# Moving part of the edge scatter out of the third convolution into the shift network, with smaller per-chunk batches left behind

A Trainium2 kernel in raw Bass, reviewed for correctness before it was run.

## The reference

~~~python
import numpy as np
import jax
import jax.numpy as jnp
def _softmax(x, axis=-1):
    return jax.nn.softmax(x, axis=axis)
def _gelu(x):
    return jax.nn.gelu(x, approximate=True)
def _silu(x):
    return jax.nn.silu(x)
def _sigmoid(x):
    return jax.nn.sigmoid(x)
def _layernorm(x, axis=-1, eps=1e-05):
    m = jnp.mean(x, axis=axis, keepdims=True)
    v = jnp.var(x, axis=axis, keepdims=True)
    return (x - m) / jnp.sqrt(v + eps)
def _scatter_add(tgt, idx, src, axis=0):
    return tgt.at[idx].add(src)
def _segment_sum(src, seg, n):
    return jax.ops.segment_sum(src, seg, n)
kernel_name = 'mk_gnn_preln_d2_gnn_r16_f1004d'
def setup_inputs(seed: int=0):
    np.random.seed(seed)
    _w = jnp.asarray
    def _rec_inputs():
        import jax
        import jax.numpy as jnp
        _gk = jax.random.key(seed)
        x = 8.953e-05 + 1 * jax.random.normal(jax.random.fold_in(_gk, 1), (6250, 32), jnp.float32)
        src = jax.random.randint(jax.random.fold_in(_gk, 2), (200000,), 0, 6250, jnp.int32)
        dst = jax.random.randint(jax.random.fold_in(_gk, 3), (200000,), 0, 6250, jnp.int32)
        _o = jnp.argsort(dst, stable=True)
        src = src[_o]
        dst = dst[_o]
        edge_attr_3 = jax.random.uniform(jax.random.fold_in(_gk, 11), (200000, 3), jnp.float32, 0.0, 0.999998)
        edge_weight1 = jax.random.uniform(jax.random.fold_in(_gk, 13), (200000, 1), jnp.float32, 0.0, 1)
        return (x, src, dst, edge_attr_3, edge_weight1)
    x, src, dst, edge_attr_3, edge_weight1 = _rec_inputs()
    def _L0_gnn_setup():
        import jax, jax.numpy as jnp
        import numpy as np
        D = 3
        KS = 5
        K = KS ** D
        S = 2 ** D
        _COMBOS = np.array([[s >> d & 1 for d in range(D)] for s in range(S)], dtype=np.int32)
        _STRIDES = np.array([KS ** (D - 1 - d) for d in range(D)], dtype=np.int32)
        def spline_basis(pseudo):
            pos = pseudo * (KS - 1)
            i0 = jnp.clip(jnp.floor(pos), 0, KS - 2).astype(jnp.int32)
            frac = pos - i0
            combos = jnp.asarray(_COMBOS)
            basis = jnp.prod(jnp.where(combos[None] == 1, frac[:, None, :], 1.0 - frac[:, None, :]), axis=-1)
            idx = jnp.sum((i0[:, None, :] + combos[None]) * jnp.asarray(_STRIDES)[None, None, :], axis=-1)
            return (basis, idx)
        def spline_conv(x, row, col, basis, idx, W, b):
            N = x.shape[0]
            Fout = W.shape[2]
            z = jnp.einsum('ni,kio->nko', x, W).reshape(N * K, Fout)
            gathered = z[col[:, None] * K + idx]
            msg = jnp.einsum('es,eso->eo', basis, gathered)
            out = jax.ops.segment_sum(msg, row, num_segments=N)
            deg = jax.ops.segment_sum(jnp.ones_like(msg[:, 0]), row, num_segments=N)
            return out / jnp.maximum(deg, 1.0)[:, None] + b
        key = jax.random.key(seed)
        ks = jax.random.split(key, 13)
        N, E, Fin, Fout = (1250, 20000, 32, 32)
        def u(k, shape, size):
            bound = 1.0 / np.sqrt(size)
            return jax.random.uniform(k, shape, jnp.float32, -bound, bound)
        return dict(x=jax.random.normal(ks[0], (N, Fin), jnp.float32), edge_index=jax.random.randint(ks[1], (2, E), 0, N, dtype=jnp.int32), pseudo=jax.random.uniform(ks[2], (E, D), jnp.float32), stn1_w=u(ks[3], (K, 1, 64), 1 * S), stn1_b=u(ks[4], (64,), 1 * S), stn2_w=u(ks[5], (K, 64, 64), 64 * S), stn2_b=u(ks[6], (64,), 64 * S), stn3_w=u(ks[7], (64, 64), 64), stn3_b=u(ks[8], (64,), 64), stn4_w=u(ks[9], (64, 3), 64), stn4_b=u(ks[10], (3,), 64), conv_w=u(ks[11], (K, Fin, Fout), Fin * S), conv_b=u(ks[12], (Fout,), Fin * S))
    _L0_gnn_all = _L0_gnn_setup()
    _L0_gnn_in = {k: v for k, v in _L0_gnn_all.items() if k in ('stn1_w', 'stn1_b', 'stn2_w', 'stn2_b', 'stn3_w', 'stn3_b', 'stn4_w', 'stn4_b', 'conv_w', 'conv_b')}
    del _L0_gnn_all
    def _L1_gnn_setup():
        import jax, jax.numpy as jnp
        import numpy as np
        N = 3125
        E = 100000
        D = 32
        H = 32
        key = jax.random.key(seed)
        ks = jax.random.split(key, 12)
        inputs = jax.random.normal(ks[0], (N, D), dtype=jnp.float32)
        e = jax.random.uniform(ks[1], (E, 1), dtype=jnp.float32)
        edge_index = jax.random.randint(ks[2], (2, E), 0, N, dtype=jnp.int64)
        s = 0.05
        W1 = jax.random.normal(ks[3], (3 * D, H), dtype=jnp.float32) * s
        b1 = jnp.zeros((H,), dtype=jnp.float32)
        W2 = jax.random.normal(ks[4], (H, H), dtype=jnp.float32) * s
        b2 = jnp.zeros((H,), dtype=jnp.float32)
        W3 = jax.random.normal(ks[5], (H, H), dtype=jnp.float32) * s
        b3 = jnp.zeros((H,), dtype=jnp.float32)
        W4 = jax.random.normal(ks[6], (H, H), dtype=jnp.float32) * s
        b4 = jnp.zeros((H,), dtype=jnp.float32)
        return {'inputs': inputs, 'e': e, 'edge_index': edge_index, 'W1': W1, 'b1': b1, 'W2': W2, 'b2': b2, 'W3': W3, 'b3': b3, 'W4': W4, 'b4': b4}
    _L1_gnn_all = _L1_gnn_setup()
    _L1_gnn_in = {k: v for k, v in _L1_gnn_all.items() if k in ('W1', 'b1', 'W2', 'b2', 'W3', 'b3', 'W4', 'b4')}
    del _L1_gnn_all
    return {'x': x, 'src': src, 'dst': dst, 'edge_attr_3': edge_attr_3, 'edge_weight1': edge_weight1, 'L0_gnn_stn1_w': _L0_gnn_in['stn1_w'], 'L0_gnn_stn1_b': _L0_gnn_in['stn1_b'], 'L0_gnn_stn2_w': _L0_gnn_in['stn2_w'], 'L0_gnn_stn2_b': _L0_gnn_in['stn2_b'], 'L0_gnn_stn3_w': _L0_gnn_in['stn3_w'], 'L0_gnn_stn3_b': _L0_gnn_in['stn3_b'], 'L0_gnn_stn4_w': _L0_gnn_in['stn4_w'], 'L0_gnn_stn4_b': _L0_gnn_in['stn4_b'], 'L0_gnn_conv_w': _L0_gnn_in['conv_w'], 'L0_gnn_conv_b': _L0_gnn_in['conv_b'], 'L1_gnn_W1': _L1_gnn_in['W1'], 'L1_gnn_b1': _L1_gnn_in['b1'], 'L1_gnn_W2': _L1_gnn_in['W2'], 'L1_gnn_b2': _L1_gnn_in['b2'], 'L1_gnn_W3': _L1_gnn_in['W3'], 'L1_gnn_b3': _L1_gnn_in['b3'], 'L1_gnn_W4': _L1_gnn_in['W4'], 'L1_gnn_b4': _L1_gnn_in['b4']}
def reference(x, src, dst, edge_attr_3, edge_weight1, L0_gnn_stn1_w, L0_gnn_stn1_b, L0_gnn_stn2_w, L0_gnn_stn2_b, L0_gnn_stn3_w, L0_gnn_stn3_b, L0_gnn_stn4_w, L0_gnn_stn4_b, L0_gnn_conv_w, L0_gnn_conv_b, L1_gnn_W1, L1_gnn_b1, L1_gnn_W2, L1_gnn_b2, L1_gnn_W3, L1_gnn_b3, L1_gnn_W4, L1_gnn_b4):
    import jax
    import jax.numpy as jnp
    def _L0_gnn_ref(x, edge_index, pseudo, stn1_w, stn1_b, stn2_w, stn2_b, stn3_w, stn3_b, stn4_w, stn4_b, conv_w, conv_b):
        import jax, jax.numpy as jnp
        import numpy as np
        D = 3
        KS = 5
        K = KS ** D
        S = 2 ** D
        _COMBOS = np.array([[s >> d & 1 for d in range(D)] for s in range(S)], dtype=np.int32)
        _STRIDES = np.array([KS ** (D - 1 - d) for d in range(D)], dtype=np.int32)
        def spline_basis(pseudo):
            pos = pseudo * (KS - 1)
            i0 = jnp.clip(jnp.floor(pos), 0, KS - 2).astype(jnp.int32)
            frac = pos - i0
            combos = jnp.asarray(_COMBOS)
            basis = jnp.prod(jnp.where(combos[None] == 1, frac[:, None, :], 1.0 - frac[:, None, :]), axis=-1)
            idx = jnp.sum((i0[:, None, :] + combos[None]) * jnp.asarray(_STRIDES)[None, None, :], axis=-1)
            return (basis, idx)
        def spline_conv(x, row, col, basis, idx, W, b):
            N = x.shape[0]
            Fout = W.shape[2]
            z = jnp.einsum('ni,kio->nko', x, W).reshape(N * K, Fout)
            gathered = z[col[:, None] * K + idx]
            msg = jnp.einsum('es,eso->eo', basis, gathered)
            out = jax.ops.segment_sum(msg, row, num_segments=N)
            deg = jax.ops.segment_sum(jnp.ones_like(msg[:, 0]), row, num_segments=N)
            return out / jnp.maximum(deg, 1.0)[:, None] + b
        N = x.shape[0]
        row, col = (edge_index[0], edge_index[1])
        basis, idx = spline_basis(pseudo)
        h = jnp.ones((N, 1), x.dtype)
        h = jax.nn.elu(spline_conv(h, row, col, basis, idx, stn1_w, stn1_b))
        h = jax.nn.elu(spline_conv(h, row, col, basis, idx, stn2_w, stn2_b))
        h = jax.nn.elu(h @ stn3_w + stn3_b)
        t = h @ stn4_w + stn4_b
        new_pseudo = jnp.clip(pseudo + t[col] - t[row], 0.0, 1.0)
        basis2, idx2 = spline_basis(new_pseudo)
        return spline_conv(x, row, col, basis2, idx2, conv_w, conv_b)
    def _L1_gnn_ref(inputs, e, edge_index, W1, b1, W2, b2, W3, b3, W4, b4):
        import jax, jax.numpy as jnp
        import numpy as np
        N = 3125
        E = 100000
        D = 32
        H = 32
        x = inputs
        src = edge_index[0]
        dst = edge_index[1]
        ex1 = e * x[src]
        ex2 = e * x[dst]
        mi = jnp.zeros_like(x).at[dst].add(ex1)
        mo = jnp.zeros_like(x).at[src].add(ex2)
        h = jnp.concatenate([mi, mo, x], axis=1)
        h = jnp.tanh(h @ W1 + b1)
        h = jnp.tanh(h @ W2 + b2)
        h = jnp.tanh(h @ W3 + b3)
        return jnp.tanh(h @ W4 + b4)
    edge_index = jnp.stack([src, dst])
    h = jnp.maximum(_layernorm(x, axis=-1), 0.0)
    x = x + _L0_gnn_ref(h, edge_index, edge_attr_3, L0_gnn_stn1_w, L0_gnn_stn1_b, L0_gnn_stn2_w, L0_gnn_stn2_b, L0_gnn_stn3_w, L0_gnn_stn3_b, L0_gnn_stn4_w, L0_gnn_stn4_b, L0_gnn_conv_w, L0_gnn_conv_b)
    h = jnp.maximum(_layernorm(x, axis=-1), 0.0)
    x = x + _L1_gnn_ref(h, edge_weight1, edge_index, L1_gnn_W1, L1_gnn_b1, L1_gnn_W2, L1_gnn_b2, L1_gnn_W3, L1_gnn_b3, L1_gnn_W4, L1_gnn_b4)
    return x
_drawn_inputs = setup_inputs
def setup_inputs(seed=0):
    import zlib
    import numpy as np
    out = dict(_drawn_inputs(seed))
    spreads = {'L1_gnn_b1': (0.0, 2.0),
     'L1_gnn_b2': (0.0, 0.8),
     'L1_gnn_b3': (0.0, 0.34),
     'L1_gnn_b4': (0.0, 0.1)}
    factors = {'edge_attr_3': 4.112,
     'edge_weight1': 8.0,
     'L0_gnn_stn1_w': 8.0,
     'L0_gnn_stn1_b': 200.0,
     'L0_gnn_stn2_w': 8.0,
     'L0_gnn_stn2_b': 8.0,
     'L0_gnn_stn3_w': 8.0,
     'L0_gnn_stn3_b': 8.0,
     'L0_gnn_stn4_w': 8.0,
     'L0_gnn_stn4_b': 8.0,
     'L0_gnn_conv_w': 3.577,
     'L1_gnn_W1': 2.744,
     'L1_gnn_W2': 4.171,
     'L1_gnn_W3': 3.167}
    for name, (base, spread) in spreads.items():
        noise = np.random.default_rng([zlib.crc32(name.encode()), seed]).standard_normal(out[name].shape)
        drawn = base * np.exp(spread * noise) if base else spread * noise
        out[name] = jnp.asarray(drawn.astype(out[name].dtype))
    for name, factor in factors.items():
        out[name] = (out[name] * factor).astype(out[name].dtype)
    return out
~~~

## The kernel before

This version passed the check below.

Parts that the change does not touch are left out, as marked.

~~~python
from contextlib import ExitStack
import numpy as np
import concourse.bass as bass
from concourse import mybir
F32 = mybir.dt.float32
F16 = mybir.dt.float16
BF16 = mybir.dt.bfloat16
I32 = mybir.dt.int32
U32 = mybir.dt.uint32
ALU = mybir.AluOpType
ACT = mybir.ActivationFunctionType
AX = mybir.AxisListType.X
PE, DVE, ACTE, POOL = (mybir.EngineType.PE, mybir.EngineType.DVE, mybir.EngineType.Activation,
                       mybir.EngineType.Pool)
ds = bass.ds
P = 128
N, F, H = 6250, 32, 64
E = 200000
ET = -(-E // (P * 32)) * 32
FULL_E, REST_E = E // ET, E % ET
SRC_SB, DST_SB = 256, 256
SRC_SHIFT, DST_SHIFT = 8, 8
NA, ND = -(-N // SRC_SB), -(-N // DST_SB)
NBUCK = NA * ND
NBLK = -(-ND * DST_SB // (4 * P)) * 4
FULL_BLK, REST = N // P, N % P
KS, K3 = 5, 125
CH = 16
def chunks_for(buckets):
    tiles = (E + (P - 1) * buckets) // P
    return -(-tiles // CH)
NCHK_B = chunks_for(NBUCK)
NT = NCHK_B * CH
EDGE_W = 3
NQ = -(-NT // P)
NCOL = max(NQ, 4)
GSLOT = 16
GT = P // GSLOT
HI = N // 64 + 1
PAD_NODE = HI * 64 - 1
NCK = -(-(-(-(E + GSLOT * N) // GSLOT)) // (2 * P)) * 2
NTS = NCK * CH
ROW_W = 4
INFO_W = 3
BLOCK_E = P * CH
NSB = -(-E // BLOCK_E)
RANKS = NSB * BLOCK_E
NPAIRS = NCK // 2
BLANK_E = RANKS + GSLOT - E
STEP = 8
DEEP = 4
ND1 = NBLK * P // DST_SB + 1
HB = NBLK // 2
STEPS = ET // STEP
EARLY = STEPS // DEEP // 4 * DEEP
assert (STEPS - EARLY) // DEEP == NCK // DEEP and NCK % DEEP == 0
FAR = 6.5e7
PSUM_AT = 1 << 25
ROWS, COLS = HI + NA, 64 + ND1
assert ROWS <= P
EPS = 1e-5
assert PAD_NODE >> SRC_SHIFT == NA - 1
class Program:
    def __init__(self, nc):
        self.nc = nc
class NormBuffers:
    def __init__(self, mean, var, std, sq):
        self.mean, self.var, self.std, self.sq = mean, var, std, sq
class TableBuffers:
    def __init__(self, ones, t_i, hit):
        self.ones, self.t_i, self.hit = ones, t_i, hit
class Steps:
    def __init__(self, eng, sem, base=0, turns=None):
        self.eng, self.sem, self.base, self.n, self.turns = eng, sem, base, 0, turns
    def add(self, ins):
        ins.then_inc(self.sem, 1)
        self.n += 1
    def wait(self):
        self.eng.wait_ge(self.sem, self.base + self.n)
        if self.turns is not None:
            self.eng.sem_inc(self.turns, 1)
    def do(self, ins):
        self.add(ins)
        self.wait()
def load_values(nc, engine, ap, most):
# ... lines 86 to 88 left out
    return values
def held(pool, name, most):
    reg = pool.alloc_register(name)
    pool.reg_mov(reg, most)
# ... lines 93 to 111 left out
def program(nc, x, src, dst, attr, wt, stn1_w, stn1_b, stn2_w, stn2_b, stn3_w, stn3_b, stn4_w,
            stn4_b, conv_w, conv_b, W1, b1, W2, b2, W3, b3, W4, b4, out):
    root = ExitStack()
    with root:
        g = Program(nc=nc)
        def sb(name, shape, dt=F32, ctx=root):
            return ctx.enter_context(nc.sbuf_tensor(name, shape, dt))
        used = []
        def sem(name):
            used.append(nc.alloc_semaphore(name=name))
# ... lines 122 to 134 left out
        g.edges_b = nc.dram_tensor("edges_b", (P * NT, EDGE_W), F32).ap()
        g.ranked = nc.dram_tensor("edges_by_rank", (RANKS + GSLOT, ROW_W), F32).ap()
        g.dst_idx = nc.dram_tensor("dst_by_rank", (NSB, P, CH), U32).ap()
        g.near_ranked = nc.dram_tensor("near_by_rank", (RANKS, H + F), F32).ap()
        g.local_rows = nc.dram_tensor("local_rows", (2, NQ * P, P), F16).ap()
        g.edge_rows = nc.dram_tensor("edge_rows", (P * ET, EDGE_W), F32).ap()
        g.edge_idx = nc.dram_tensor("edge_idx", (P * ET,), U32).ap()
        g.bucket_ends = nc.dram_tensor("bucket_ends", (NBUCK,), F32).ap()
        g.tab_b = nc.dram_tensor("tab_b", (NQ * P, 2), I32).ap()
        g.tab_k = nc.dram_tensor("tab_by_kind", (2, NQ * P), I32).ap()
        g.hi_rows = nc.dram_tensor("hi_rows", (2, ET, P), F16).ap()
        g.degrees = nc.dram_tensor("degrees", (NBLK * P, 1), F32).ap()
        g.group_info = nc.dram_tensor("group_info", (NCK * P, INFO_W), F32).ap()
        g.h1_rows = nc.dram_tensor("h1_rows", (NBLK * P, H + F), F32).ap()
        g.near_h = nc.dram_tensor("near_h", (P * NTS, F), F32).ap()
        g.dst_rows = nc.dram_tensor("dst_rows", (NTS, P), F16).ap()
        g.t_rows = nc.dram_tensor("t_rows", (NBLK * P, 4), F32).ap()
# ... lines 152 to 164 left out
        g.node_in = sb("node_in_chunk", [P, NCK])
        g.group_n = sb("group_n", [P, NCK], U32)
        g.base = sb("base_block", [1, NCK], I32)
        g.edge_run, g.near_run = sb("edge_run_of_group", [P, 2, NPAIRS], U32), sb("near_run_of_group", [P, 2, NPAIRS], U32)
        g.left = sb("group_left", [P, 2, NPAIRS])
        with ExitStack() as c:
# ... lines 171 to 191 left out
        with ExitStack() as c:
            g.hparts = sb("hparts", [P, 2, NBLK, 3, F], BF16, c)
            g.edges = (g.edges[:, :, :].rearrange("p t w -> p (t w)")[:, 0:NT * EDGE_W]
                       .rearrange("p (t w) -> p t w", w=EDGE_W))
            g.table_b, g.table_k = sb("table_b", [1, NQ * P, 2], I32, c), sb("table_by_kind", [1, 2, NQ * P], I32, c)
            with ExitStack() as c1:
# ... lines 198 to 200 left out
def sort_edges(g, c, x, src, dst, attr, wt):
# ... lines 202 to 206 left out
    TWOS = STEP // 2
# ... lines 208 to 211 left out
    NTR = -(-ET // P)
    acc = c.enter_context(nc.psum_tensor("acc_s", [P, 2, 512], F32))
    ptr = c.enter_context(nc.psum_tensor("ptr_s", [P, 2, 512], F32))
    pg = c.enter_context(nc.psum_tensor("pg_s", [P, 2, 2, 512], F32))
    HALF = STEP // 2
# ... lines 217 to 236 left out
    attr_in, wt_in = sbl("attr_in", [P, ET, 3]), sbl("wt_in", [P, ET])
    edge = sbl("edge", [P, ET, EDGE_W])
    hi, sa = sbl("src_hi", [P, ET]), sbl("src_block", [P, ET])
    no_edge = sbl("no_edge", [P, NT // 8, EDGE_W])
    rows16 = sbl("rows16_hi", [P, 4, P], F16)
    s_src, s_dst, s_attr, s_wt = sem("s_src_loaded"), sem("s_dst_loaded"), sem("s_attr_loaded"), sem("s_wt_loaded")
# ... lines 243 to 246 left out
    PARTS = 1 + (REST_E > 0)
    FILLS = 16 * (8 + 1 + 2)
    with nc.Block() as block:
        @block.sync
        def _(sp):
            sp.wait_ge(s_zeroed, 1)
            for buf, flat, done in ((src_i, src, s_src), (dst_i, dst, s_dst)):
                sp.dma_start(buf[0:FULL_E, :],
                             flat[0:FULL_E * ET].rearrange("(p t) -> p t", p=FULL_E)).then_inc(done, 16)
                if REST_E:
                    sp.dma_start(buf[FULL_E:FULL_E + 1, 0:REST_E],
                                 flat[FULL_E * ET:E].rearrange("(o t) -> o t", o=1)).then_inc(done, 16)
            for buf, rows, done in ((attr_in[:, :, :], attr, s_attr), (wt_in[:, :].unsqueeze(2), wt, s_wt)):
                sp.dma_start(buf[0:FULL_E],
                             rows[0:FULL_E * ET, :].rearrange("(p t) k -> p t k", p=FULL_E)).then_inc(done, 16)
                if REST_E:
                    sp.dma_start(buf[FULL_E:FULL_E + 1, 0:REST_E],
                                 rows[FULL_E * ET:E, :].unsqueeze(0)).then_inc(done, 16)
            sp.dma_start(g.x[:, 0:FULL_BLK, :],
                         x[0:FULL_BLK * P, :].rearrange("(b p) f -> p b f", p=P)).then_inc(s_nodes, 16)
# ... lines 267 to 279 left out
            sp.wait_ge(s_cells, 1)
            sp.dma_start(g.edge_rows.rearrange("(p t) w -> p t w", p=P), edge[:, :, :]).then_inc(s_edge_out, 16)
        @block.gpsimd
        def _(pool):
# ... lines 284 to 385 left out
    with nc.Block() as block:
        @block.gpsimd
        def _(pool):
# ... lines 389 to 393 left out
            for q in range(64):
                pool.indirect_dma_start(g.group_info, bass.IndirectOffsetOnAxis(first_u[:, q:q + 1], 0),
                                        info[:, q, :], None, bounds_check=last_group,
                                        oob_is_err=False).then_inc(s_scat, 16)
            pool.wait_ge(s_scat, 64 * 16)
        @block.vector
# ... lines 400 to 554 left out
    LOOP = STEPS // DEEP
    def all_steps(eng, step):
        with eng.Fori(0, LOOP - 1) as i:
            for r in range(DEEP):
# ... lines 559 to 561 left out
    with nc.Block() as block:
        @block.sync
        def _(sp):
# ... lines 565 to 577 left out
            sp.wait_ge(s_idx_b, STEPS)
            sp.dma_start(g.edge_idx.rearrange("(p t) -> p t", p=P), idx_b[:, :]).then_inc(s_idx_out, 16)
            sp.wait_ge(s_idx_out, 16)
            sp.wait_ge(s_h_put, 16)
        @block.vector
        def _(dve):
# ... lines 584 to 604 left out
            def places(i, r):
# ... lines 606 to 620 left out
                st.do(dve.tensor_scalar(high_i[:, :], place_i[:, STEP:2 * STEP], 7, None, ALU.logical_shift_right))
                dve.wait_ge(s_sent[r], i * (STEP * 16) + 16)
                st.add(dve.tensor_copy(idx[:, r, :], place_i[:, 0:STEP]))
                st.do(dve.scalar_tensor_tensor(idx_b[:, ds(k * STEP, STEP)], low_i[:, :], float(NT), high_i[:, :],
# ... lines 625 to 627 left out
                assert st.n == 9
            def step(i, r, follows):
                if follows:
                    hots(i * DEEP + (r + 1), (r + 1) % 2, i * (DEEP // 2) + ((r + 1) // 2 + 1))
# ... lines 632 to 635 left out
        def _(act):
            def columns(k, half):
                act.wait_ge(s_row_free, k + 1)
                act.activation(ptr[:, half, 0:STEP], hi16[:, ds(k * STEP, STEP)], ACT.Copy)
                act.activation(ptr[:, half, STEP:2 * STEP], sa16[:, ds(k * STEP, STEP)], ACT.Copy).then_inc(s_column, 1)
            def step(i, r, follows):
                k, half = i * DEEP + r, r % 2
                if follows:
# ... lines 644 to 650 left out
                last.then_inc(s_table, 1)
                act.wait_ge(s_sent[r], i * (STEP * 16) + 16)
                act.activation(stage[:, r, :, :], row_of[:, ds(k * STEP, STEP), :], ACT.Copy).then_inc(s_stage, 1)
            columns(0, 0)
            all_steps(act, step)
        @block.tensor
        def _(pe):
            pe.sem_inc(s_gat, 2)
            pe.sem_inc(s_cnt, 1)
            pe.sem_inc(s_chosen, 2)
            def step(i, r, follows):
                k, half = i * DEEP + r, r % 2
                pe.wait_ge(s_table, k + 1)
# ... lines 664 to 677 left out
        def _(pool):
            g.open_sent(pool, s_sent)
            last_rank = held(pool, "last_rank", E - 1)
            def step(i, r, follows):
                k = i * DEEP + r
                pool.wait_ge(s_stage, k + 1)
                pool.wait_ge(s_idx, k + 1)
                pool.sem_inc(s_tick, 1)
                for q in range(STEP):
                    pool.indirect_dma_start(g.ranked, bass.IndirectOffsetOnAxis(idx[:, r, q:q + 1], 0),
                                            stage[:, r, q, :], None, bounds_check=last_rank,
                                            oob_is_err=False).then_inc(s_sent[r], 16)
            all_steps(pool, step)
            for r in range(DEEP):
                pool.wait_ge(s_sent[r], LOOP * STEP * 16 + 16)
    group_tables(g, c, ptr)
def group_tables(g, c, ptr):
# ... lines 695 to 697 left out
    NB = len(blocks)
    COL = NB * P + 1
# ... lines 700 to 712 left out
    LANES = 160
    top = lambda w, c0, n: ptr[0:1, 0, w * LANES + c0:w * LANES + c0 + n]
    lanes = lambda w, s: ptr[:, w - 1, LANES + s * NCK:LANES + (s + 1) * NCK]
    with nc.Block() as block:
        @block.sync
        def _(sp):
            for b, (c0, n) in enumerate(blocks):
                sp.dma_start(info_in[0:n, b, :, :].rearrange("c j w -> c (j w)"),
                             g.group_info[c0 * P:(c0 + n) * P, :].rearrange("(c j) w -> c (j w)", j=P)).then_inc(s_in, 16)
            with nc.allow_non_contiguous_dma(reason="one value for a node"):
                sp.dma_start(g.rdeg[:, :], g.degrees.rearrange("(b p) o -> p (b o)", p=P)).then_inc(s_in, 16)
        @block.vector
        def _(dve):
# ... lines 726 to 738 left out
            st.do(dve.tensor_scalar(even[:, :], odd[:, :], -1.0, 1.0, ALU.mult, ALU.add))
            dve.wait_ge(s_in, (NB + 1) * 16)
            for b, (c0, n) in enumerate(blocks):
                for w in range(INFO_W):
# ... lines 743 to 870 left out
def first_conv(g, c, stn1_w, stn1_b):
    nc, sem = g.nc, g.sem
    sb = lambda n, s, d=F32: g.sb(n, s, d, c)
    XY, STRIPS, PER = KS * KS, 4, CH // 4
# ... lines 875 to 900 left out
    LOOP = NCK // 2
# ... lines 902 to 910 left out
    with ExitStack() as c_ps:
        pa = c_ps.enter_context(nc.psum_tensor("pa1", [P, 2, 512], F32))
        ph = c_ps.enter_context(nc.psum_tensor("ph1", [P, 2, 512], F32))
        pn = c_ps.enter_context(nc.psum_tensor("pn1", [P, 2, 512], F32))
        with nc.Block() as block:
# ... lines 916 to 929 left out
            def _(pool):
                last_run = held(pool, "last_edge_run", (RANKS - GSLOT) * ROW_W)
                def fetch(m):
# ... lines 933 to 937 left out
                    for s in range(2):
                        pool.indirect_dma_start(runs[:, s, :, :].rearrange("p k w -> p (k w)"), None,
                                                rank_runs(g.ranked),
                                                bass.IndirectOffsetOnAxis(run_idx[:, s:s + 1], 0),
                                                bounds_check=last_run, oob_is_err=False).then_inc(s_run, 16)
                for m in range(4):
                    fetch(m)
# ... lines 945 to 950 left out
            def _(dve):
# ... lines 952 to 966 left out
                BASE, S = st.n, 2
# ... lines 968 to 1111 left out
    NTR = -(-NTS // P)
# ... lines 1113 to 1118 left out
    with ExitStack() as c_ps:
        pd = c_ps.enter_context(nc.psum_tensor("pd1", [P, 2, 512], F32))
        with nc.Block() as block:
# ... lines 1122 to 1157 left out
            def _(sp):
                rows = g.h1_rows.rearrange("(b p) f -> p b f", p=P)
                sp.wait_ge(s_h1, 1)
                sp.dma_start(rows[:, :, 0:H], z[:, :, :]).then_inc(s_put, 16)
                for m in range(NTR):
                    n = min(P, NTS - m * P)
# ... lines 1164 to 1168 left out
def second_conv(g, c, w_dram):
# ... lines 1170 to 1173 left out
    KP = P // width
    HALF = CH // 2
    ROUNDS, TR = 4, CH // 4
    LOOP = NCK // 2
# ... lines 1178 to 1192 left out
    TURNS = EARLY // DEEP
    READY = NSB // 2
# ... lines 1195 to 1202 left out
    pa = c.enter_context(nc.psum_tensor("c2_pa", [P, 4, 512], F32))
    py = c.enter_context(nc.psum_tensor("c2_py", [P, 512], F32))
    pf = c.enter_context(nc.psum_tensor("c2_pf", [P, 512], F32))
    pn = c.enter_context(nc.psum_tensor("c2_pn", [P, 512], F32))
    planes = c.enter_context(nc.psum_tensor("c2_planes", [P, 512], F32))
# ... lines 1208 to 1223 left out
    with nc.Block() as block:
        @block.sync
        def _(sp):
            def bring_idx(j, b):
                sp.dma_start(idx[:, b, :], g.dst_idx[ds(j, 1), :, :].rearrange("o p q -> (o p) q")).then_inc(s_idx[b], 16)
            def store(n, b):
                sp.wait_ge(s_near[b], n * (CH * 16) + CH * 16)
# ... lines 1231 to 1236 left out
            def bring_edges(i, r):
                step = i * DEEP + r
                sp.wait_ge(sending.s_sent[r], i * (STEP * 16) + 16)
                sp.dma_start(sending.rows[:, r, :, :], edge_rows[:, ds(step * STEP, STEP), :]).then_inc(sending.s_in[r], 16)
                sp.dma_start(sending.idx[:, r, :], edge_idx[:, ds(step * STEP, STEP)]).then_inc(sending.s_in[r], 16)
            for b in range(2):
                bring_idx(b, b)
# ... lines 1244 to 1266 left out
        def _(pool):
            last_node, last_run = held(pool, "last_node_of_h", NBLK * P - 1), held(pool, "last_near_run", (RANKS - GSLOT) * (H + F))
            last_place = held(pool, "last_early_place", P * NT - 1)
            def fetch(n, b, first):
# ... lines 1271 to 1274 left out
                for q in range(CH):
                    pool.indirect_dma_start(near[:, b, q, :], None, g.h1_rows,
                                            bass.IndirectOffsetOnAxis(idx[:, b, q:q + 1], 0),
                                            bounds_check=last_node, oob_is_err=False).then_inc(s_near[b], 16)
            def fetch_runs(m, stored):
                for b in range(2):
# ... lines 1281 to 1286 left out
                for s in range(2):
                    pool.indirect_dma_start(runs[:, s, :, :].rearrange("p k f -> p (k f)").bitcast(I32), None,
                                            rank_runs(g.near_ranked).bitcast(I32),
                                            bass.IndirectOffsetOnAxis(run_idx[:, s:s + 1], 0),
                                            bounds_check=last_run, oob_is_err=False).then_inc(s_run, 16)
            def send_edges(i, r):
                pool.wait_ge(sending.s_in[r], i * 32 + 32)
                pool.sem_inc(s_tick, 1)
                for q in range(STEP):
                    pool.indirect_dma_start(g.edges_b, bass.IndirectOffsetOnAxis(sending.idx[:, r, q:q + 1], 0),
                                            sending.rows[:, r, q, :], None, bounds_check=last_place,
                                            oob_is_err=False).then_inc(sending.s_sent[r], 16)
            g.open_sent(pool, sending.s_sent)
            fetch(0, 0, True)
# ... lines 1301 to 1316 left out
            for r in range(DEEP):
                pool.wait_ge(sending.s_sent[r], TURNS * (STEP * 16) + 16)
        @block.vector
        def _(dve):
# ... lines 1321 to 1333 left out
            PART = 7
            BASE, S = st.n, 2 * PART
# ... lines 1336 to 1344 left out
            def make_basis(k, half, part):
                st = Steps(dve, s_dve, k * S + BASE + (S - PART if part else 0))
                at = g.edges[:, ds(k * CH + part * HALF, HALF), :]
                tiles = slice(half * CH + part * HALF, half * CH + (part + 1) * HALF)
                st.do(dve.tensor_copy(v.pos[:, :, :], at[:, :, 0:3]))
                hat_z = spline_hats(dve, st, v, HALF)
# ... lines 1351 to 1413 left out
        def _(pe):
# ... lines 1415 to 1419 left out
            def outer_products(k, half, rnd, loads):
# ... lines 1421 to 1424 left out
                for j in range(TR):
                    q = rnd * TR + j
                    for r in range(4):
                        at = slice(32 * r, 32 * r + 32)
                        last = pe.matmul(pa[0:K3, r, 0:TR * P].rearrange("p (f j s) -> p f j s", j=TR, s=2)[:, :, j, :],
                                         basis[at, q // HALF, q % HALF, :],
# ... lines 1431 to 1469 left out
def shift_network(g, c, stn2_b, stn3_w, stn3_b, stn4_w, stn4_b):
# ... lines 1471 to 1476 left out
        with nc.Block() as block:
            @block.sync
            def _(sp):
                sp.dma_start(b2v[:, :], stn2_b.rearrange("(o f) -> o f", o=1).to_broadcast([P, H])).then_inc(s_b, 16)
            @block.vector
            def _(dve):
                st = Steps(dve, s_dve)
                dve.wait_ge(s_b, 16)
                z = ph[:, :, :]
                st.do(dve.tensor_tensor(z, z, g.rdeg[:, :].unsqueeze(2).to_broadcast([P, NBLK, H]), ALU.mult))
                st.do(dve.tensor_tensor(z, z, b2v[:, :].unsqueeze(1).to_broadcast([P, NBLK, H]), ALU.add))
                def exp():
                    dve.sem_inc(s_min, 1)
                    dve.wait_ge(s_exp, 1)
                elu_nodes(dve, st, z, e2[:, :, :], exp)
            @block.scalar
            def _(act):
                act.wait_ge(s_min, 1)
                act.activation(e2[:, :, :], e2[:, :, :], ACT.Exp).then_inc(s_exp, 1)
    NG = NBLK // 4
    hT, h3 = sb("h2T", [H, NBLK * P]), sb("h3", [H, NBLK * P])
    e3 = hT
    w3, b3, w4, b4 = sb("w3", [H, H]), sb("b3", [H, 1]), sb("w4", [H, 3]), sb("b4", [P, 3])
    t, rest = sb("t", [P, NBLK, 4]), sb("t_rest", [P, 2, HB, 3])
    s_w, s_tr, s_hT, s_d3, s_h3 = sem("s_w34"), sem("s_tr2"), sem("s_hT"), sem("s_dense3"), sem("s_h3pre")
    s_dve, s_min, s_exp, s_elu, s_t = sem("s_dve_h"), sem("s_min3"), sem("s_exp3"), sem("s_elu3"), sem("s_t")
    s_ht, s_put = sem("s_ht_rows"), sem("s_ht_put")
    with ExitStack() as c1:
        pt = c1.enter_context(nc.psum_tensor("pt2", [P, 2, 512], F32))
        pd = c1.enter_context(nc.psum_tensor("pd2", [P, 2, 512], F32))
        pf = c1.enter_context(nc.psum_tensor("pf2", [P, 512], F32))
        with nc.Block() as block:
            @block.sync
            def _(sp):
                with nc.allow_non_contiguous_dma(reason="a bias column"):
                    sp.dma_start(b3[:, :], stn3_b.rearrange("(f o) -> f o", o=1)).then_inc(s_w, 16)
                sp.dma_start(w3[:, :], stn3_w).then_inc(s_w, 16)
                sp.dma_start(w4[:, :], stn4_w).then_inc(s_w, 16)
                sp.dma_start(b4[:, :], stn4_b.rearrange("(o f) -> o f", o=1).to_broadcast([P, 3])).then_inc(s_w, 16)
                sp.wait_ge(s_ht, 1)
                sp.dma_start(g.t_rows.rearrange("(b p) w -> p b w", p=P), t[:, :, :]).then_inc(s_put, 16)
                sp.wait_ge(s_put, 16)
            @block.tensor
            def _(pe):
                pe.wait_ge(s_w, 64)
                def dense(n):
                    pe.wait_ge(s_hT, n + 1)
                    if n >= 2:
                        pe.wait_ge(s_h3, n - 1)
                    pe.matmul(pd[0:H, n % 2, :], w3[:, :], hT[:, n * 512:(n + 1) * 512], start=True,
                              stop=True).then_inc(s_d3, 1)
                for n in range(NG):
                    if n >= 2:
                        pe.wait_ge(s_hT, n - 1)
                    for b in range(4):
                        last = pe.transpose(pt[0:H, n % 2, b * P:(b + 1) * P], ph[:, n * 4 + b, :], g.ident[:, :])
                    last.then_inc(s_tr, 1)
                    if n:
                        dense(n - 1)
                dense(NG - 1)
                pe.wait_ge(s_elu, 1)
                for b in range(NBLK):
                    last = pe.matmul(pf[:, b * 3:(b + 1) * 3], h3[:, b * P:(b + 1) * P], w4[:, :], start=True, stop=True)
                last.then_inc(s_t, 1)
            @block.scalar
            def _(act):
                act.wait_ge(s_w, 64)
                for n in range(NG):
                    act.wait_ge(s_tr, n + 1)
                    act.activation(hT[:, n * 512:(n + 1) * 512], pt[0:H, n % 2, :], ACT.Copy).then_inc(s_hT, 1)
# ... lines 1547 to 1572 left out
def third_conv(g, c, x, w_dram):
# ... lines 1574 to 1576 left out
    KP = P // F
    HALF = CH // 2
    ROUNDS, TR = 4, CH // 4
    LOOP = NCK // 2
    REP = P // (2 * F)
# ... lines 1582 to 1589 left out
    near, bits = sb("near", [P, 2, CH, F]), sb("lane_bits", [P, 3], I32)
    sending = Sending(g, c, "c3")
    outer = sb("products", [K3, 2, F, P])
    fold = sb("fold", [P, F])
    turned, y = sb("group_out_turned", [P, P]), sb("group_out", [P, F])
    hot = sb("node_hot", [P, 2 * P])
    own_idx = sb("own_idx", [P, DEEP], U32)
    own, own_wide, own_pos = sb("own_shift", [P, 2, 4]), sb("own_wide", [P, CH, 3]), sb("own_pos", [P, CH, 3])
    in_tile, of_group = sb("in_tile", [P, CH]), sb("of_group", [P, P])
    rows = sb("dst_rows_in", [P, 2, CH * P], F16)
    hot_lo = sb("dst_hot", [P, 2, 2, CH * P], BF16)
    hot_hi, num_hi = sb("dst_hot_hi", [P, 2, CH, HB], F16), sb("dst_num_hi", [P, CH, HB], F16)
# ... lines 1602 to 1605 left out
    s_own_idx = sm("own_idx")
    s_tick, s_pe_turn = sm("turns"), sm("pe_turns")
    s_basis, s_outer, s_kept, s_used = sm("basis"), sm("outer"), sm("outer_kept"), sm("outer_used")
    s_turned, s_fold, s_y = sm("out_turned"), sm("out_folded"), sm("y")
# ... lines 1610 to 1613 left out
    pa = c.enter_context(nc.psum_tensor("c3_pa", [P, 4, 512], F32))
    py = c.enter_context(nc.psum_tensor("c3_py", [P, 512], F32))
    pt = c.enter_context(nc.psum_tensor("c3_pt", [P, 2, 512], F32))
    small = c.enter_context(nc.psum_tensor("c3_small", [P, 512], F32))
# ... lines 1618 to 1621 left out
    TAIL = 4
    def all_chunks(eng, chunk):
        for half in range(2):
            chunk(0, half, half == 0, NCK)
        with eng.Fori(0, LOOP - 1 - TAIL // 2) as i:
            for half in range(2):
                chunk(i + 1, half, False, NCK)
        for n in range(TAIL):
            chunk(LOOP - TAIL // 2 + n // 2, n % 2, False, TAIL - 1 - n)
    near_rows = g.near_h.rearrange("(p t) f -> p t f", p=P)
    edge_rows = g.edge_rows.rearrange("(p t) w -> p t w", p=P)
    edge_idx = g.edge_idx.rearrange("(p t) -> p t", p=P)
    with nc.Block() as block:
        @block.sync
        def _(sp):
            sp.wait_ge(s_set, 1)
            sp.dma_start(weights[:, :, :], w_dram).then_inc(s_w, 16)
            sp.dma_start(g.x[:, 0:FULL_BLK, :], x[0:FULL_BLK * P, :].rearrange("(b p) f -> p b f", p=P)).then_inc(s_x, 16)
            sp.dma_start(g.x[0:REST, FULL_BLK, :], x[FULL_BLK * P:N, :]).then_inc(s_x, 16)
            def dst_rows(k, half):
                sp.dma_start(rows[:, half, :], g.dst_rows[ds(k * CH, CH), :].rearrange("t e -> (t e)").unsqueeze(0)
                             .to_broadcast([P, CH * P])).then_inc(s_row[half], 16)
            def four_chunks(i, last):
                for n in range(DEEP):
                    k = i * DEEP + n
                    if not last or n < DEEP - 2:
                        sp.wait_ge(s_dst, k + 1)
                        dst_rows(k + 2, n % 2)
                    sp.wait_ge(s_basis, k * 2 + 2)
                    sp.dma_start(near[:, n % 2, :, :], near_rows[:, ds(k * CH, CH), :]).then_inc(s_back[n % 2], 16)
                    sp.wait_ge(sending.s_sent[n], i * (STEP * 16) + 16)
                    step = i * DEEP + (EARLY + n)
                    sp.dma_start(sending.rows[:, n, :, :], edge_rows[:, ds(step * STEP, STEP), :]).then_inc(sending.s_in[n], 16)
                    sp.dma_start(sending.idx[:, n, :], edge_idx[:, ds(step * STEP, STEP)]).then_inc(sending.s_in[n], 16)
            for half in range(2):
                dst_rows(half, half)
            with sp.Fori(0, NCK // DEEP - 1) as i:
                four_chunks(i, False)
            four_chunks(NCK // DEEP - 1, True)
            sp.wait_ge(s_x, 32)
        @block.gpsimd
        def _(pool):
            g.open_sent(pool, sending.s_sent)
            g.open_sent(pool, s_own, DEEP)
            last_node, last_place = held(pool, "last_node_of_t", NBLK * P - 1), held(pool, "last_place", P * NT - 1)
            with pool.Fori(0, NCK // DEEP) as i:
                for half in range(2):
                    pool.wait_ge(s_own[half], i * 32 + 16)
                pool.tensor_copy(own_idx[:, :], g.group_n[:, ds(i * DEEP, DEEP)]).then_inc(s_own_idx, 1)
                pool.wait_ge(s_own_idx, i + 1)
                for n in range(DEEP):
                    k = i * DEEP + n
                    pool.wait_ge(s_own[n % 2], i * 32 + (n // 2 * 16 + 16))
                    pool.wait_ge(s_wide, k + 1)
                    pool.sem_inc(s_tick, 1)
                    pool.indirect_dma_start(own[:, n % 2, :], None, g.t_rows,
                                            bass.IndirectOffsetOnAxis(own_idx[:, n:n + 1], 0),
                                            bounds_check=last_node, oob_is_err=False).then_inc(s_own[n % 2], 16)
                    pool.wait_ge(sending.s_in[n], i * 32 + 32)
                    pool.sem_inc(s_tick, 1)
                    for q in range(STEP):
                        pool.indirect_dma_start(g.edges_b, bass.IndirectOffsetOnAxis(sending.idx[:, n, q:q + 1], 0),
                                                sending.rows[:, n, q, :], None, bounds_check=last_place,
                                                oob_is_err=False).then_inc(sending.s_sent[n], 16)
            for n in range(DEEP):
                pool.wait_ge(sending.s_sent[n], NCK // DEEP * (STEP * 16) + 16)
        @block.vector
        def _(dve):
            st = Steps(dve, s_dve)
            st.add(dve.memset(total[:, :, :], 0.0))
            st.add(dve.memset(g.x[:, :, :], 0.0))
            st.do(dve.tensor_copy(num_hi[:, :, :], g.iota16[:, 0:HB].unsqueeze(1).to_broadcast([P, CH, HB])))
            st.do(dve.tensor_scalar(bits[:, 0:1], g.nodecol_i[:, 0:1], 4, 1, ALU.logical_shift_right, ALU.bitwise_and))
            st.do(dve.tensor_copy(side[:, 1:2], bits[:, 0:1]))
            st.do(dve.tensor_scalar(side[:, 0:1], side[:, 1:2], -1.0, 1.0, ALU.mult, ALU.add))
            st.do(dve.tensor_tensor(fold[:, :], g.ident[:, 0:F], g.ident[:, F:2 * F], ALU.add))
            for n in range(2, KP):
                st.do(dve.tensor_tensor(fold[:, :], fold[:, :], g.ident[:, n * F:(n + 1) * F], ALU.add))
            part = xy[:, 1, 0:1]
            st.do(dve.tensor_scalar(bits[:, 1:2], g.nodecol_i[:, 0:1], 3, None, ALU.logical_shift_right))
            st.do(dve.tensor_copy(part, bits[:, 1:2]))
            st.do(dve.tensor_scalar(in_tile[:, :], g.iotaf[:, 0:CH], part, None, ALU.is_equal))
            st.do(dve.tensor_scalar(bits[:, 2:3], g.nodecol_i[:, 0:1], GT - 1, None, ALU.bitwise_and))
            st.do(dve.tensor_copy(part, bits[:, 2:3]))
            st.do(dve.tensor_scalar(of_group[:, :].rearrange("p (n s) -> p n s", s=GSLOT),
                                    g.iotaf[:, 0:GT].unsqueeze(2).to_broadcast([P, GT, GSLOT]), part, None,
                                    ALU.is_equal))
            for n, value in enumerate((1.0, -1.0, -2.0, -3.0)):
                st.add(dve.memset(offsets[:, n:n + 1], value))
            st.wait()
            dve.sem_inc(s_set, 1)
            dve.sem_inc(s_outer, 2 * ROUNDS)
            dve.sem_inc(s_basis, 4)
# ... lines 1715 to 1718 left out
            BASE, PART = st.n, 2
            def dst_hots(k, half, filled):
                dve.wait_ge(s_row[half], filled * 16)
                dve.wait_ge(s_got, k * ROUNDS + 4)
                for b in range(2):
                    dve.tensor_scalar(hot_lo[:, half, b, :], rows[:, half, :], g.nodecol[:, b:b + 1], None, ALU.is_equal)
                dve.tensor_tensor(hot_hi[:, half, :, :], num_hi[:, :, :],
                                  g.dst_hi[:, ds(k * CH, CH)].unsqueeze(2).to_broadcast([P, CH, HB]),
                                  ALU.is_equal).then_inc(s_dst, 1)
            def choose(k, half, rnd):
                dve.wait_ge(s_dst, k + 1)
                dve.wait_ge(s_got, k * ROUNDS + (rnd + 1 + 2 * ROUNDS))
                tiles = slice(rnd * TR, (rnd + 1) * TR)
                dve.tensor_tensor(chosen[:, tiles, :, :].rearrange("p j h d -> p (j h) d"),
                                  pt[:, rnd % 2, 0:TR * HB * 3].rearrange("p (n d) -> p n d", d=3),
# ... lines 1734 to 1982 left out
def bucket_rows(g, c, W1):
    nc, sem = g.nc, g.sem
    NG, PER = NBLK // 4, 512 // (2 * F)
    DEEP_R = 4
# ... lines 1987 to 1990 left out
    ptr = c.enter_context(nc.psum_tensor("ptr", [P, 2, 512], F32))
    ph = c.enter_context(nc.psum_tensor("ph", [P, 2, 512], F32))
    pw = c.enter_context(nc.psum_tensor("pw", [P, 4, 512], F32))
# ... lines 1994 to 1998 left out
    with nc.Block() as block:
        @block.sync
        def _(sp):
            for r in range(4):
                for k in range(2):
                    sp.dma_start(w_both[r * F:(r + 1) * F, k * F:(k + 1) * F], W1[k * F:(k + 1) * F, :]).then_inc(s_w1, 16)
            sp.dma_start(g.edges[:, :, :], g.edges_b.rearrange("(p t) w -> p t w", p=P)).then_inc(s_edges, 16)
            sp.dma_start(g.table_b[0:1, :, :], g.tab_b.unsqueeze(0)).then_inc(s_table, 16)
            for kind in range(2):
# ... lines 2008 to 2075 left out
def second_layer(g, c, W1, b1, W2, b2, W3, b3, W4, b4, out):
    nc, sem = g.nc, g.sem
    sb = lambda n, s, d=F32: g.sb(n, s, d, c)
    NJ = DST_SB // P
    assert SRC_SB == DST_SB
    SH = CH // 2
    NC = NT // SH
    TURNS = NC // 2
    NBS = NA * NJ
    Q = SH // 2
    WIDE = NJ * F
# ... lines 2087 to 2091 left out
    W_LOADS = sum(copies + P // F for _, _, _, copies in layers)
    with ExitStack() as c_ps:
# ... lines 2094 to 2103 left out
        acc = c_ps.enter_context(nc.psum_tensor("acc_upper_low", [P, 7 * 512], F32))
# ... lines 2105 to 2107 left out
        pg = c_ps.enter_context(nc.psum_tensor("pg3", [P, 512], F32))
# ... lines 2109 to 2321 left out
    NG = NBLK // 4
    STACK = P // F
    SUPERS = -(-NG // STACK)
# ... lines 2325 to 2330 left out
    pt = c.enter_context(nc.psum_tensor("pt4", [P, 2, 512], F32))
    pd = c.enter_context(nc.psum_tensor("pd4", [P, 4, 512], F32))
    pb = c.enter_context(nc.psum_tensor("pb4", [P, 2, 512], F32))
    stacked = lambda s: min(STACK, NG - s * STACK)
    strip = lambda r: slice(r * F, (r + 1) * F)
    with nc.Block() as block:
# ... lines 2337 to 2351 left out
        def _(pe):
            pe.wait_ge(s_w, W_LOADS * 16)
            def turn(n):
                if n >= 2:
                    pe.wait_ge(s_in, n - 1)
                for b in range(4):
                    last = pe.transpose(pt[0:2 * F, n % 2, b * P:(b + 1) * P], cat[:, n * 4 + b, :], g.ident[:, :])
                last.then_inc(s_tr, 1)
            def first_layer(s, r):
                n = s * STACK + r
                pe.wait_ge(s_in, n + 1)
                if s and r == 0:
                    pe.wait_ge(s_act[0], s)
# ... lines 2365 to 2407 left out
        def _(dve):
# ... lines 2409 to 2416 left out
            for s in range(SUPERS + 1):
                for r in range(stacked(s) if s < SUPERS else 0):
                    n = s * STACK + r
                    dve.wait_ge(s_tr, n + 1)
                    if n >= 2:
                        dve.wait_ge(s_mm[0], n - 1)
                    dve.tensor_copy(catT[:, n % 2, :], pt[0:2 * F, n % 2, :]).then_inc(s_in, 1)
                if s:
                    add_up(s - 1)
_INS = ['x', 'src', 'dst', 'edge_attr_3', 'edge_weight1', 'L0_gnn_stn1_w', 'L0_gnn_stn1_b',
# ... lines 2427 to 2429 left out
def kernel(**inputs):
# ... lines 2431 to 2434 left out
    for name in _INS:
        a = np.ascontiguousarray(inputs[name])
        arrays[f"in_{name}"] = a
        args.append(nc.dram_tensor(f"in_{name}", a.shape, mybir.dt.from_np(a.dtype), kind="ExternalInput").ap())
    out = nc.dram_tensor("out_0", (N, F), F32, kind="ExternalOutput").ap()
# ... lines 2440 to 2443 left out
~~~

## The change

The scatter of edge rows into `edges_b` is spread over otherwise idle Pool time: some steps run during the second convolution and the rest during the third. This change gives the shift network, whose Pool queue was idle, a share of 148 columns, and cuts each third-convolution chunk from eight columns to seven. The middle share is loaded into its own SBUF buffers in one go. It is then sent as indirect DMAs with at most four steps of eight outstanding.

~~~diff
--- before.py
+++ after.py
@@ -52,8 +52,10 @@
 ND1 = NBLK * P // DST_SB + 1
 HB = NBLK // 2
 STEPS = ET // STEP
 EARLY = STEPS // DEEP // 4 * DEEP
+LATE = STEP - 1
+MIDDLE = NCK
 assert (STEPS - EARLY) // DEEP == NCK // DEEP and NCK % DEEP == 0
 FAR = 6.5e7
 PSUM_AT = 1 << 25
 ROWS, COLS = HI + NA, 64 + ND1
@@ -1500,8 +1502,10 @@
     t, rest = sb("t", [P, NBLK, 4]), sb("t_rest", [P, 2, HB, 3])
     s_w, s_tr, s_hT, s_d3, s_h3 = sem("s_w34"), sem("s_tr2"), sem("s_hT"), sem("s_dense3"), sem("s_h3pre")
     s_dve, s_min, s_exp, s_elu, s_t = sem("s_dve_h"), sem("s_min3"), sem("s_exp3"), sem("s_elu3"), sem("s_t")
     s_ht, s_put = sem("s_ht_rows"), sem("s_ht_put")
+    send_rows, send_idx = g.sb("middle_rows", [P, MIDDLE, EDGE_W], F32, c), g.sb("middle_idx", [P, MIDDLE], U32, c)
+    s_in, s_sent, s_tick = sem("s_middle_rows_in"), sem("s_middle_edges_sent"), sem("s_pool_turns_middle")
     with ExitStack() as c1:
         pt = c1.enter_context(nc.psum_tensor("pt2", [P, 2, 512], F32))
         pd = c1.enter_context(nc.psum_tensor("pd2", [P, 2, 512], F32))
         pf = c1.enter_context(nc.psum_tensor("pf2", [P, 512], F32))
@@ -1512,11 +1516,28 @@
                     sp.dma_start(b3[:, :], stn3_b.rearrange("(f o) -> f o", o=1)).then_inc(s_w, 16)
                 sp.dma_start(w3[:, :], stn3_w).then_inc(s_w, 16)
                 sp.dma_start(w4[:, :], stn4_w).then_inc(s_w, 16)
                 sp.dma_start(b4[:, :], stn4_b.rearrange("(o f) -> o f", o=1).to_broadcast([P, 3])).then_inc(s_w, 16)
+                middle = slice(EARLY * STEP, EARLY * STEP + MIDDLE)
+                sp.dma_start(send_rows[:, :, :], g.edge_rows.rearrange("(p t) w -> p t w", p=P)[:, middle, :]
+                             ).then_inc(s_in, 16)
+                sp.dma_start(send_idx[:, :], g.edge_idx.rearrange("(p t) -> p t", p=P)[:, middle]).then_inc(s_in, 16)
                 sp.wait_ge(s_ht, 1)
                 sp.dma_start(g.t_rows.rearrange("(b p) w -> p b w", p=P), t[:, :, :]).then_inc(s_put, 16)
                 sp.wait_ge(s_put, 16)
+            @block.gpsimd
+            def _(pool):
+                last_place = held(pool, "last_middle_place", P * NT - 1)
+                pool.wait_ge(s_in, 32)
+                for n in range(MIDDLE):
+                    if n % STEP == 0:
+                        if n >= DEEP * STEP:
+                            pool.wait_ge(s_sent, (n - (DEEP - 1) * STEP) * 16)
+                        pool.sem_inc(s_tick, 1)
+                    pool.indirect_dma_start(g.edges_b, bass.IndirectOffsetOnAxis(send_idx[:, n:n + 1], 0),
+                                            send_rows[:, n, :], None, bounds_check=last_place,
+                                            oob_is_err=False).then_inc(s_sent, 16)
+                pool.wait_ge(s_sent, MIDDLE * 16)
             @block.tensor
             def _(pe):
                 pe.wait_ge(s_w, 64)
                 def dense(n):
@@ -1648,12 +1669,12 @@
                         sp.wait_ge(s_dst, k + 1)
                         dst_rows(k + 2, n % 2)
                     sp.wait_ge(s_basis, k * 2 + 2)
                     sp.dma_start(near[:, n % 2, :, :], near_rows[:, ds(k * CH, CH), :]).then_inc(s_back[n % 2], 16)
-                    sp.wait_ge(sending.s_sent[n], i * (STEP * 16) + 16)
-                    step = i * DEEP + (EARLY + n)
-                    sp.dma_start(sending.rows[:, n, :, :], edge_rows[:, ds(step * STEP, STEP), :]).then_inc(sending.s_in[n], 16)
-                    sp.dma_start(sending.idx[:, n, :], edge_idx[:, ds(step * STEP, STEP)]).then_inc(sending.s_in[n], 16)
+                    sp.wait_ge(sending.s_sent[n], i * (LATE * 16) + 16)
+                    at = k * LATE + (EARLY * STEP + MIDDLE)
+                    sp.dma_start(sending.rows[:, n, 0:LATE, :], edge_rows[:, ds(at, LATE), :]).then_inc(sending.s_in[n], 16)
+                    sp.dma_start(sending.idx[:, n, 0:LATE], edge_idx[:, ds(at, LATE)]).then_inc(sending.s_in[n], 16)
             for half in range(2):
                 dst_rows(half, half)
             with sp.Fori(0, NCK // DEEP - 1) as i:
                 four_chunks(i, False)
@@ -1678,14 +1699,14 @@
                                             bass.IndirectOffsetOnAxis(own_idx[:, n:n + 1], 0),
                                             bounds_check=last_node, oob_is_err=False).then_inc(s_own[n % 2], 16)
                     pool.wait_ge(sending.s_in[n], i * 32 + 32)
                     pool.sem_inc(s_tick, 1)
-                    for q in range(STEP):
+                    for q in range(LATE):
                         pool.indirect_dma_start(g.edges_b, bass.IndirectOffsetOnAxis(sending.idx[:, n, q:q + 1], 0),
                                                 sending.rows[:, n, q, :], None, bounds_check=last_place,
                                                 oob_is_err=False).then_inc(sending.s_sent[n], 16)
             for n in range(DEEP):
-                pool.wait_ge(sending.s_sent[n], NCK // DEEP * (STEP * 16) + 16)
+                pool.wait_ge(sending.s_sent[n], NCK // DEEP * (LATE * 16) + 16)
         @block.vector
         def _(dve):
             st = Steps(dve, s_dve)
             st.add(dve.memset(total[:, :, :], 0.0))
~~~

## The check

The check is the build for the chip, then a run in the instruction-level simulator with its race detector on. The run must end, and the outputs must be finite and agree with the reference within bounds. The ways it can end:

A. it passes
B. a data race: two accesses to the same memory (SBUF, PSUM or DRAM) that nothing orders, a PSUM bank conflict among them
C. a semaphore race: a wait that different increments can meet, or an increment or clear that is not ordered with a wait and can change what the wait sees
D. deadlock or hang: instructions wait on each other for ever, whether the build finds the cycle, the simulator stops, or the run times out
E. NaN or inf turns up in an output or on the way
F. wrong values: finite, but they differ from the reference by more than the check allows
G. a read of memory that was never written or still holds another tile's data, or an access out of bounds
H. the build refuses the kernel: no space, an operand or instruction that the hardware rules do not allow, or a check of the builder such as low-precision accumulation
I. the chip stops the program with an error

## The review, before the run

**Column coverage.** `ET` is 1568, `STEPS` 196, `EARLY` 48 and `NCK` 148.
- The second convolution sends columns 0 to 383, and the middle slice is 384 to 531.
- The third convolution starts at `k * LATE + (EARLY * STEP + MIDDLE)`, which is 7k + 532. For k = 147 that is 1561, so the slice ends at 1568.
- 384 + 148 + 1036 = 1568, so every column is sent exactly once and no slice leaves the tensor.

**Third-convolution semaphores.**
- `sending.s_in[n]` still gains 32 per trip, from two loads, against `i * 32 + 32`.
- `sending.s_sent[n]` starts at 16 through `open_sent`, judging by the waits. It now gains 7 * 16 = 112 per trip.
- SP waits for `i * (LATE * 16) + 16`, and the closing wait is 37 * 112 + 16. Both match.
- Each wait asks for everything issued so far on that semaphore, so nothing later can stand in. The unused eighth column of `sending.rows` and `sending.idx` is neither written nor read.

**Middle buffers.** `send_rows` and `send_idx` are written once by SP and read by Pool after `pool.wait_ge(s_in, 32)`. That is the full count of the two loads. Nothing overwrites them, and `pool.wait_ge(s_sent, MIDDLE * 16)` drains all 148 sends before the block ends. Their size is 1776 + 592 bytes per partition, which is small.

**DRAM.** `edge_rows` and `edge_idx` were completed in the sort phase and are already read the same way in the second convolution. Scatter places are distinct per edge, and the bound `P * NT - 1` is the one used in the neighbouring phases. The early scatter is drained before its block ends. `bucket_rows` reads `edges_b` after the third convolution's closing waits.

**Deadlock.** SP issues both loads before it waits on `s_ht`, and Pool depends only on those loads and its own DMAs. At n = 32 the wait is for 128 with 512 issued, so every wait can be reached.

**Numerics.** The same rows go to the same places, so the values do not change.

**Least trusted: the rolling wait on one `s_sent`.** The line is `pool.wait_ge(s_sent, (n - (DEEP - 1) * STEP) * 16)`.
- At n = 32, Pool has started 32 indirect DMAs, all incrementing `s_sent`, for a possible 512. The wait asks for 128, meant as "the first eight have finished".
- Nothing ties the 128 to those eight. Engine completions from DMAs 8 to 31 can fill the count while one of the first eight is still pending.
- The same holds at n = 40 (256 of 640) and on through n = 144 (1920 of 2304). Each time 24 surplus DMAs are in flight on the counter.
- The Trainium skill's page "DMA: Bandwidth & Descriptors" describes this case. Two DMAs in flight sharing one semaphore can satisfy a wait early, and one semaphore per in-flight slot is the remedy.

The neighbouring code follows that remedy. The other scatter loops use `s_sent[r]` or `sending.s_sent[n]`, one per depth, and wait for everything issued on it. `s_near[b]`, `s_row[half]` and `s_own[n % 2]` are split the same way, and `s_src`, `s_dst`, `s_attr` and `s_wt` are separate for each input array. The 64 sends on `s_scat` are waited for only in full.

The early release would corrupt no data, because the wait only paces the queue and no buffer is reused. A detector that looks only at memory would stay silent. One that checks whether a wait's threshold has a unique set of increments should object at n = 32. A detector that treats the Pool queue as completing in order would let it through.

**Remaining doubts.** SBUF space and Pool registers for `last_middle_place` depend on lines not shown, but the additions are small.

Chances: A 0.25, B 0.04, C 0.62, D 0.02, E 0.01, F 0.01, G 0.01, H 0.03, I 0.01.

Forecast: C

## The result

The version failed with a semaphore race.

~~~text
SemaphoreRace: Pool (I-5380) waits for semaphore $191 s_middle_edges_sent >= 128, which can be met by Pool (I-5344) (incremented it to 16), Pool (I-5345) (incremented it to 32), Pool (I-5346) (incremented it to 48), Pool (I-5347) (incremented it to 64), Pool (I-5348) (incremented it to 80), Pool (I-5349) (incremented it to 96), Pool (I-5350) (incremented it to 112), Pool (I-5351) (incremented it to 128) and also by Pool (I-5371) (incremented it to 400), Pool (I-5372) (incremented it to 416), Pool (I-5373) (incremented it to 432), Pool (I-5374) (incremented it to 448), Pool (I-5375) (incremented it to 464), Pool (I-5376) (incremented it to 480), Pool (I-5377) (incremented it to 496), Pool (I-5378) (incremented it to 512): on hardware the wait may pass after either.
~~~

## The repair

A later version passed the same check. Against the failing version:

~~~diff
--- before.py
+++ after.py
@@ -1498,19 +1498,20 @@
     NG = NBLK // 4
     hT, h3 = sb("h2T", [H, NBLK * P]), sb("h3", [H, NBLK * P])
     e3 = hT
     w3, b3, w4, b4 = sb("w3", [H, H]), sb("b3", [H, 1]), sb("w4", [H, 3]), sb("b4", [P, 3])
     t, rest = sb("t", [P, NBLK, 4]), sb("t_rest", [P, 2, HB, 3])
     s_w, s_tr, s_hT, s_d3, s_h3 = sem("s_w34"), sem("s_tr2"), sem("s_hT"), sem("s_dense3"), sem("s_h3pre")
     s_dve, s_min, s_exp, s_elu, s_t = sem("s_dve_h"), sem("s_min3"), sem("s_exp3"), sem("s_elu3"), sem("s_t")
     s_ht, s_put = sem("s_ht_rows"), sem("s_ht_put")
     send_rows, send_idx = g.sb("middle_rows", [P, MIDDLE, EDGE_W], F32, c), g.sb("middle_idx", [P, MIDDLE], U32, c)
-    s_in, s_sent, s_tick = sem("s_middle_rows_in"), sem("s_middle_edges_sent"), sem("s_pool_turns_middle")
+    s_in, s_tick = sem("s_middle_rows_in"), sem("s_pool_turns_middle")
+    s_sent = [sem(f"s_middle_edges_sent{r}") for r in range(DEEP)]
     with ExitStack() as c1:
         pt = c1.enter_context(nc.psum_tensor("pt2", [P, 2, 512], F32))
         pd = c1.enter_context(nc.psum_tensor("pd2", [P, 2, 512], F32))
         pf = c1.enter_context(nc.psum_tensor("pf2", [P, 512], F32))
         with nc.Block() as block:
             @block.sync
             def _(sp):
                 with nc.allow_non_contiguous_dma(reason="a bias column"):
                     sp.dma_start(b3[:, :], stn3_b.rearrange("(f o) -> f o", o=1)).then_inc(s_w, 16)
@@ -1522,27 +1523,31 @@
                              ).then_inc(s_in, 16)
                 sp.dma_start(send_idx[:, :], g.edge_idx.rearrange("(p t) -> p t", p=P)[:, middle]).then_inc(s_in, 16)
                 sp.wait_ge(s_ht, 1)
                 sp.dma_start(g.t_rows.rearrange("(b p) w -> p b w", p=P), t[:, :, :]).then_inc(s_put, 16)
                 sp.wait_ge(s_put, 16)
             @block.gpsimd
             def _(pool):
                 last_place = held(pool, "last_middle_place", P * NT - 1)
                 pool.wait_ge(s_in, 32)
-                for n in range(MIDDLE):
-                    if n % STEP == 0:
-                        if n >= DEEP * STEP:
-                            pool.wait_ge(s_sent, (n - (DEEP - 1) * STEP) * 16)
-                        pool.sem_inc(s_tick, 1)
-                    pool.indirect_dma_start(g.edges_b, bass.IndirectOffsetOnAxis(send_idx[:, n:n + 1], 0),
-                                            send_rows[:, n, :], None, bounds_check=last_place,
-                                            oob_is_err=False).then_inc(s_sent, 16)
-                pool.wait_ge(s_sent, MIDDLE * 16)
+                sent = [0] * DEEP
+                for at in range(0, MIDDLE, STEP):
+                    r = at // STEP % DEEP
+                    if sent[r]:
+                        pool.wait_ge(s_sent[r], sent[r] * 16)
+                    pool.sem_inc(s_tick, 1)
+                    for n in range(at, min(at + STEP, MIDDLE)):
+                        sent[r] += 1
+                        pool.indirect_dma_start(g.edges_b, bass.IndirectOffsetOnAxis(send_idx[:, n:n + 1], 0),
+                                                send_rows[:, n, :], None, bounds_check=last_place,
+                                                oob_is_err=False).then_inc(s_sent[r], 16)
+                for r in range(DEEP):
+                    pool.wait_ge(s_sent[r], sent[r] * 16)
             @block.tensor
             def _(pe):
                 pe.wait_ge(s_w, 64)
                 def dense(n):
                     pe.wait_ge(s_hT, n + 1)
                     if n >= 2:
                         pe.wait_ge(s_h3, n - 1)
                     pe.matmul(pd[0:H, n % 2, :], w3[:, :], hT[:, n * 512:(n + 1) * 512], start=True,
                               stop=True).then_inc(s_d3, 1)
~~~

## Why

**The fault.** The shift network's Pool block counts all 148 sends on one semaphore. Each send ends in `.then_inc(s_sent, 16)`. Before each batch of at most eight, from n = 32 on, Pool runs `pool.wait_ge(s_sent, (n - (DEEP - 1) * STEP) * 16)`. The threshold lies below the total already issued, so it asks for "some 128" rather than "the first eight".

**The arithmetic.**
- At n = 32 the threshold is (32 - 3 * 8) * 16 = 128, the `>= 128` in the message.
- By then 32 sends have been issued, able to add 32 * 16 = 512.
- The message's first set takes the count from 16 to 128 in steps of 16. Those are sends 1 to 8, n = 0 to 7.
- Its second set takes the count from 400 to 512. 400 / 16 = 25 and 512 / 16 = 32, so these are sends 25 to 32, n = 24 to 31, the fourth batch.

Counted as if sends finished in order, the fourth batch only carries the count from 384 to 512. The message takes those eight as able to supply the 128 in place of n = 0 to 7. Each send's 16 increments come from separate DMA engines, so engines that run ahead can also add increments of later sends while another engine still owes its increments for n = 0 to 7. No wait separates the four batches, so the code does not order their completions. The Trainium skill's page "DMA: Bandwidth & Descriptors" says that the engines of a DMA finish independently and that two DMAs in flight on one semaphore can satisfy a wait early.

The expression runs at n = 32, 40, ... 144, which is 15 waits. Each has 24 more sends issued than it asks for. The message reports only the one at 128. The other 14 have the same form, but whether the tool would report them is not shown.

**The repair.** The lines that remove the fault are `s_sent = [sem(f"s_middle_edges_sent{r}") for r in range(DEEP)]`, the choice `r = at // STEP % DEEP`, and `pool.wait_ge(s_sent[r], sent[r] * 16)`.
- Batch b uses semaphore b % 4, and `sent[r]` counts what has been issued on it.
- The first reuse is at `at` = 32, where `sent[0]` is 8. The wait is for 128 and exactly 128 can have been added.
- Every later wait likewise asks for the whole of what is issued on its semaphore, so only one set of increments can meet it.
- The limit on depth stays: after the wait at most 24 sends are open, and at most eight more follow.
- The closing loop drains totals of 40, 40, 36 and 32 sends, 148 in all.

This is a cure rather than a silencing: the wait now means what the pacing needs, that the batch four back has landed.

**What has nothing to do with it.** The loads on `s_in` are waited for at their full 32. The closing `pool.wait_ge(s_sent, MIDDLE * 16)` also asked for everything issued and was sound. The third convolution's move to `LATE`, the slice at `k * LATE + (EARLY * STEP + MIDDLE)` and the new buffers are unchanged by the repair and passed with it.

**Not settled.** The evidence does not show why the tool names the first and fourth batches and not the second or third. Dropping the rolling wait and keeping only the closing one should also remove the message, but it would give up the pacing. That is not run.

## On a chip

On a chip the wait could pass early, since the DMAs in flight share a semaphore and their engines finish independently. By the code this would not corrupt the edge rows: no buffer is reused behind that wait, and the closing wait still asks for all 148 sends. What is lost is the bound on open sends. The Trainium skill's page "Debugging Trainium Hangs" lists too many descriptors on the Pool queue as a cause of hangs; nothing shown says whether this block's sends would come to that.

## The review in hindsight

The review chose the right letter and named the line. The deciding step was to compare the threshold with what had already been issued: "The wait asks for 128, meant as "the first eight have finished"", against a possible 512. It then noted that "Nothing ties the 128 to those eight". The tool names the same wait, the same first eight sends, and an alternative set drawn from the later ones the review pointed at.

The comparison with neighbouring loops was the second good step. `sending.s_sent[n]` has one semaphore per depth and is waited for in full, and the repair takes that form.

The review left open whether a detector would treat the Pool queue as completing in order, and kept 0.25 for a pass. The message closes that: this check does not credit issue order on the Pool queue as completion order for these DMAs, so the doubt can be dropped. Its remark that an early release would corrupt no data agrees with the code.

## What to carry to other kernels

When a change paces DMAs with a rolling wait, compare the threshold with the sum of increments already issued on that semaphore. If the threshold is smaller and no wait separates the later DMAs from the counted ones, increments of later DMAs can count towards it, and issuing all of them from one queue does not help. Use one semaphore per slot of depth and wait each time for everything issued on it. Check this even where the wait guards no buffer, because the check refused this wait although it only paced a queue.
